# A change to a kernel

A Trainium2 kernel in raw Bass. Each change is traced through the code before it is run; then its result is given, and at the end why.

## The inputs

From the reference program:

~~~python
kernel_name = 'mk_seq_postln_d2_jaxref_r4_9a4b2d'
~~~

The reference program's inputs, by name, type and shape:

~~~text
L0_attn_x: float32 [2, 2048, 256]
L0_attn_rms1_w: float32 [256]
L0_attn_rms2_w: float32 [256]
L0_attn_in_proj_w: float32 [1024, 256]
L0_attn_conv_w: float32 [512, 4]
L0_attn_conv_b: float32 [512]
L0_attn_x_proj_w: float32 [48, 512]
L0_attn_dt_proj_w: float32 [512, 16]
L0_attn_dt_proj_b: float32 [512]
L0_attn_A_log: float32 [512, 16]
L0_attn_D_skip: float32 [512]
L0_attn_out_proj_w: float32 [256, 512]
L0_attn_fc1_w: float32 [512, 256]
L0_attn_fc1_b: float32 [512]
L0_attn_fc2_w: float32 [512, 512]
L0_attn_fc2_b: float32 [512]
L0_attn_fc3_w: float32 [256, 512]
L0_attn_fc3_b: float32 [256]
L0_ffn_Wr: float32 [256, 8]
L0_ffn_Wg: float32 [8, 256, 128]
L0_ffn_Wu: float32 [8, 256, 128]
L0_ffn_Wd: float32 [8, 128, 256]
L0_ffn_Sg: float32 [256, 256]
L0_ffn_Su: float32 [256, 256]
L0_ffn_Sd: float32 [256, 256]
L0_ffn_expert_bias: float32 [8]
L1_attn_Wq: float32 [256, 256]
L1_attn_Wk: float32 [256, 256]
L1_attn_Wv: float32 [256, 256]
L1_attn_Wo: float32 [256, 256]
L1_ffn_ln_g: float32 [256]
L1_ffn_ln_b: float32 [256]
L1_ffn_w_qkv_l: float32 [256, 1536]
L1_ffn_w_out_l: float32 [512, 256]
L1_ffn_null_q: float32 [256]
L1_ffn_rt_q: float32 [1, 256]
L1_ffn_rt_kv: float32 [1, 256]
L1_ffn_rms_g: float32 [256]
L1_ffn_w_q_h: float32 [256, 512]
L1_ffn_w_kv_h: float32 [256, 8, 128]
L1_ffn_null_kv: float32 [2, 8, 64]
L1_ffn_w_out_h: float32 [512, 256]
~~~

## The kernel

This version passes the check below. Parts that the changes do not touch are left out, as marked.

~~~python
import math
from contextlib import ExitStack
import concourse.bass as bass
from concourse import mybir
F32 = mybir.dt.float32
BF16 = mybir.dt.bfloat16
F32R = mybir.dt.float32r
I32 = mybir.dt.int32
U32 = mybir.dt.uint32
ALU = mybir.AluOpType
ACT = mybir.ActivationFunctionType
AXX = mybir.AxisListType.X
P = 128
D = 256
DH = D // P
# ... lines 16 to 18 left out
GT = 4
GN = GT * P
GROUPS = TOK // GN
# ... lines 22 to 38 left out
class Alloc:
# ... lines 40 to 45 left out
    def sb(self, name, shape, dt=F32):
        return self.ctx.enter_context(self.nc.sbuf_tensor(f"{self.tag}_{name}", shape, dt))
    def ps(self, name, shape=(P, GN), dt=F32):
        return self.ctx.enter_context(self.nc.psum_tensor(f"{self.tag}_{name}", list(shape), dt))
    def sem(self, name):
        self.sems.append(self.nc.alloc_semaphore(name=f"{self.tag}_{name}"))
# ... lines 52 to 100 left out
MB = DI // P
NS = 16
# ... lines 103 to 106 left out
RMS_EPS = 1e-6
# ... lines 108 to 114 left out
Q = 2 * NS
ON_PE, ON_DVE = 2, (0, 1, 3)
DR, SR, RR, CR = 6, 4, 4, 3
# ... lines 118 to 151 stand in the diff
    order = [("turn1", 0, k) for k in range(DH)] + [("conv", 0, ON_PE)] + [("rows", 0, 0), ("steps", 0, 0), ("steps", 0, 1)]
# ... lines 153 to 159 stand in the diff
def emptied(kind, i, k):
    return {"turn1": ("xT1_full", DH * i + k + 1), "project": ("u_out", MB * i + k + 1), "conv": ("conv_done", MB * (i - 1) + k + 1) if i else ("first_conv", 1), "rows": ("dbc_out", i + 1),
            "steps": ("dt_abs", MB * i + k + 1), "back": ("back_out", GT * i + k + 1),
            "mix": ("x1_full", GT * i + k + 1), "gates": ("z_out", GT * i + k + 1),
            "turn2": ("xT2_full", DH * i + k + 1), "hidden1": ("h1_done", HB * i + k + 1),
            "hidden2": ("h2_done", HB * i + k + 1), "out": ("y_out", GT * i + k + 1)}[kind]
def mamba_phase(nc, X, K, I):
    with ExitStack() as ctx:
# ... lines 168 to 184 left out
        xs1, xs2 = A.sb("xs1", [P, GT, D]), A.sb("xs2", [P, GT, D])
        xT1, xT2 = A.sb("xT1", [P, DH, GN]), A.sb("xT2", [P, DH, GN])
# ... lines 187 to 195 left out
        last = A.sb("last", [P, NS, MB])
        ss1, ss2, rstd1, rstd2 = (A.sb(n, [P, GT]) for n in ("ss1", "ss2", "rstd1", "rstd2"))
# ... lines 198 to 211 left out
        S = {n: A.sem(n) for n in (
            "x_first", "x_rest", "w_first", "w_in", "a_exp", "ln_raw", "ln_one", "a_neg", "made", "diags", "stat3", "root_in1", "root_in2", "root_in3",
            "squared1", "rstd1_done", "xs1_full", "xT1_full", "halo", "u_out", "opened", "conv_in", "conv_step", "first_taps", "first_conv", "first_abs", "first_ex", "first_w", "first_rest", "first_log", "first_log_full", "first_dt",
            "taps_made", "taps_stored", "conv_done", "u_full", "b_step", "b_split",
            "dbc_out", "rows_stored",
            "ramp_out", "dt_abs", "ex_done", "w_done", "one_off", "rest_done", "log_raw", "log_done", "log_full", "dt_done", "wdt_done", "w_moved",
# ... lines 218 to 243 left out
        LAST = GROUPS - 1
# ... lines 245 to 254 left out
        def _(sp):
# ... lines 256 to 301 left out
            for k in range(CR):
                for came in (b_in, c_in):
                    sp.wait_ge(came[k], 16 * len(range(k, Q * GROUPS, CR)))
        @block.gpsimd
        def _(pool):
# ... lines 307 to 316 left out
            def weigh(i, q):
                n = Q * i + q
# ... lines 319 to 322 left out
                                op=ALU.mult).then_inc(S["seen_full"], 1)
            def root(k, ss, rstd, i):
                pool.wait_ge(S["squared" + k], i + 1)
# ... lines 326 to 331 stand in the diff
                g.tensor_tensor(out=xi, in0=xi, in1=xs2[:, :, :], op=ALU.add).then_inc(S["x1_added"], 1)
            def finishes(i):
                pool.wait_ge(S["var3"], i + 1)
                since(pool, "x_done", GT * i)
                g.tensor_scalar(mv[:, :, 1], mv[:, :, 1], 1.0, LN_EPS, ALU.mult, ALU.add).then_inc(S["root_in3"], 1)
                g.tensor_scalar(shift3[:, :], mv[:, :, 0], -1.0, 0.0, ALU.mult, ALU.add).then_inc(S["root_in3"], 1)
                pool.wait_ge(S["root_in3"], 2 * i + 2)
                g.tensor_tensor(out=rstd3[:, :], in0=mv[:, :, 1], in1=K["neghalf"][:, :], op=ALU.pow).then_inc(S["rstd3_done"], 1)
                pool.wait_ge(S["rstd3_done"], i + 1)
                g.tensor_tensor(out=shift3[:, :], in0=shift3[:, :], in1=rstd3[:, :], op=ALU.mult).then_inc(S["shift3_done"], 1)
            def dt_rest(i, h):
                pool.wait_ge(S["one_off"], 2 * i + h)
                g.tensor_tensor(out=flat(ex[:, :, :]), in0=half(dt, h), in1=flat(ex[:, :, :]), op=ALU.subtract).then_inc(S["rest_done"], 1)
            def dt_log(i, h):
                pool.wait_ge(S["log_done"], 2 * i + h)
                pool.wait_ge(S["rest_done"], 2 * i + h + 1)
                g.tensor_tensor(out=flat(ln[:, :, :]), in0=flat(ln[:, :, :]), in1=flat(ex[:, :, :]), op=ALU.subtract).then_inc(S["log_full"], 1)
            def dt_sum(i, h):
                pool.wait_ge(S["log_full"], 2 * i + h + 1)
                g.tensor_tensor(out=half(dt, h), in0=flat(ramp[:, :, :]), in1=flat(ln[:, :, :]), op=ALU.add).then_inc(S["dt_done"], 1)
            def dt_weight(i, h):
                pool.wait_ge(S["dt_done"], 2 * i + h + 1)
                since(pool, "w_moved", 2 * (2 * i + h))
                g.tensor_tensor(out=flat(wdt[:, :, :]), in0=half(dt, h), in1=u_half(i, h), op=ALU.mult).then_inc(S["wdt_done"], 1)
            def body(i):
                one, two, front = i >= 1, i >= 2, i < LAST
                for q in range(Q):
                    weigh(i, q)
                    if q == 2:
                        dt_rest(i, 1)
                    if q == 3 and front:
                        root("1", ss1, rstd1, i + 1)
                    if q == 4:
                        dt_log(i, 1)
                    if q == 5:
# ... lines 367 to 396 stand in the diff
            t = nc.tensor
            pe.wait_ge(S["w_first"], FIRST)
            pe.wait_ge(S["made"], MADE)
# ... lines 400 to 407 left out
            def turn1(f, hh):
                pe.wait_ge(S["xs1_full"], f + 1)
                out = take("turn1", f, hh)
                for j in range(GT):
# ... lines 412 to 421 stand in the diff
                for hh in range(DH):
                    ins = t.matmul(opening(m)[:, :], w_in[:, hh, m * P:(m + 1) * P], xT1[:, hh, :], start=(hh == 0), stop=(hh == DH - 1))
                ins.then_inc(S["opened"], 1)
            def project(f, m):
                pe.wait_ge(S["xT1_full"], DH * (f + 1))
                out = take("project", f, m)
                for hh in range(DH):
                    ins = t.matmul(out[:, :], w_in[:, hh, m * P:(m + 1) * P], xT1[:, hh, :], start=(hh == 0), stop=(hh == DH - 1))
                fill(ins, "project", f, m)
            def conv(f, m):
# ... lines 432 to 447 left out
            def steps(f, m):
# ... lines 449 to 452 left out
            def back(i, j):
# ... lines 454 to 458 left out
            def mix(i, j):
# ... lines 460 to 464 left out
            def gates(i, j):
# ... lines 466 to 470 left out
            def hidden1(i, m):
                pe.wait_ge(S["xT2_full"], DH * (i + 1))
                out = take("hidden1", i, m)
                for hh in range(DH):
                    ins = t.matmul(out[:, :], w_fc1[:, hh, m * P:(m + 1) * P], xT2[:, hh, :], start=(hh == 0), stop=(hh == DH - 1))
                fill(ins, "hidden1", i, m)
            def hidden2(i, m):
                pe.wait_ge(S["h1_done"], HB * (i + 1))
                out = take("hidden2", i, m)
                for k in range(HB):
                    ins = t.matmul(out[:, :], w_fc2[:, k, m * P:(m + 1) * P], h1[:, k, :], start=(k == 0), stop=(k == HB - 1))
                fill(ins, "hidden2", i, m)
            def outputs(i, j):
# ... lines 484 to 509 left out
            def body(i):
                one, two, front = i >= 1, i >= 2, i < LAST
                for q in range(Q):
# ... lines 513 to 518 left out
                    for kind, j, k in step_units(i, q):
# ... lines 520 to 541 left out
                        if kind == "hidden2":
                            hidden2(j, k)
            turn1(0, 0)
            turn1(0, 1)
            for m in range(MB):
                first_project(m)
            conv(0, ON_PE)
            pe.wait_ge(S["diags"], MB)
            rows(0)
            steps(0, 0)
            steps(0, 1)
            pe.wait_ge(S["w_in"], LOADED)
            for i in range(GROUPS):
# ... lines 555 to 568 stand in the diff
                hidden1(LAST, m)
            for m in range(HB):
                hidden2(LAST, m)
            for j in range(GT):
                outputs(LAST, j)
        @block.scalar
        def _(act):
# ... lines 576 to 594 left out
            def turned1(f, hh):
                out = filled("turn1", f, hh)
                a.activation(xT1[:, hh, :], out[:, :], ACT.Copy, scale=rms1[:, hh:hh + 1]).then_inc(S["xT1_full"], 1)
            def halos(f):
# ... lines 599 to 602 left out
                a.activation(ubuf[:, :, 0:CONV - 1], ubuf[:, :, GN:GN + CONV - 1], ACT.Copy, scale=goes_on[:, f:f + 1]).then_inc(S["halo"], 1)
                act.wait_ge(S["halo"], f + 1)
            def projected(f, m):
                out = filled("project", f, m)
                a.activation(ubuf[:, m, CONV - 1:], out[:, :], ACT.Copy).then_inc(S["u_out"], 1)
            def first_projected(m):
                act.wait_ge(S["opened"], m + 1)
                out = opening(m)
                a.activation(ubuf[:, m, CONV - 1:], out[:, :], ACT.Copy).then_inc(S["u_out"], 1)
# ... lines 612 to 635 left out
            def conv_out(f, m):
                out = filled("conv", f, m)
                since(act, "dt_done", 2 * f)
                a.activation(pre(m // 2)[:, m % 2, :], out[:, :], ACT.Identity, bias=conv_b[:, m:m + 1]).then_inc(S["conv_done"], 1)
            def convolved(f):
                act.wait_ge(S["conv_done"], MB * f)
                since(act, "skipped", 2 * f - 1)
                since(act, "wdt_done", 2 * f - 1)
                a.preload_act_table_set("silu_and_others")
                for h in range(2):
                    a.activation(u_half(f, h), flat(pre(h)[:, :, :]), ACT.Silu).then_inc(S["u_full"], 1)
                a.preload_act_table_set(LN_SET)
            def rows_out(f):
                out = filled("rows", f, 0)
                a.activation(dbc, out[0:48, :], ACT.Copy).then_inc(S["dbc_out"], 1)
# ... lines 651 to 657 left out
            def steps_exp(f, h):
                n = 2 * f + h
                act.wait_ge(S["dt_abs"], 2 * (n + 1))
                a.activation(ex[:, :, :], ex[:, :, :], ACT.Exp, scale=-1.0).then_inc(S["ex_done"], 1)
# ... lines 662 to 672 left out
            def turned_back(i, j):
                out = filled("back", i, j)
                a.activation(gated[:, j, :], out[:, :], ACT.Copy).then_inc(S["back_out"], 1)
            def mixed(i, j):
                out = filled("mix", i, j)
                since(act, "x1_added", i)
                a.activation(xs2[:, j, :], out[:, 0:D], ACT.Copy).then_inc(S["x1_full"], 1)
            def squares2(i):
                act.wait_ge(S["x1_full"], GT * (i + 1))
                since(act, "rstd2_done", i)
                for j in range(GT):
                    ins = a.activation(xT2[:, j // 2, j % 2 * D:(j % 2 + 1) * D], xs2[:, j, :], ACT.Square, accum_out=ss2[:, j:j + 1])
                ins.then_inc(S["squared2"], 1)
            def scaled2(i):
                act.wait_ge(S["rstd2_done"], i + 1)
                act.wait_ge(S["x1_added"], i + 1)
# ... lines 689 to 694 stand in the diff
            def gates_out(i, j):
                out = filled("gates", i, j)
                a.activation(gz[:, j, :], out[:, :], ACT.Copy).then_inc(S["z_out"], 1)
            def gates(i):
# ... lines 699 to 702 left out
            def hidden1(i, m):
                out = filled("hidden1", i, m)
                a.activation(h1[:, m, :], out[:, :], ACT.Relu, bias=b_fc1[:, m:m + 1]).then_inc(S["h1_done"], 1)
            def hidden2(i, m):
                out = filled("hidden2", i, m)
                a.activation(h2[:, m, :], out[:, :], ACT.Relu, bias=b_fc2[:, m:m + 1]).then_inc(S["h2_done"], 1)
            def outputs(i, j):
                out = filled("out", i, j)
                a.activation(xg(i, j), out[:, 0:D], ACT.Copy).then_inc(S["y_out"], 1)
            def normalized(i, j):
                act.wait_ge(S["shift3_done"], i + 1)
                a.activation(xg(i, j), xg(i, j), ACT.Identity, scale=rstd3[:, j:j + 1], bias=shift3[:, j:j + 1]).then_inc(S["x_done"], 1)
# ... lines 715 to 720 left out
            def moves(i, h):
                n = Q * i + NS * h
                act.wait_ge(S["wdt_done"], 2 * i + h)
                for mm in range(2):
                    since(act, "drive_done", 2 * n - 1 + mm)
                    a.activation(weight[mm][:, :], wdt[:, mm, :], ACT.Copy).then_inc(S["w_moved"], 1)
            def decays(n):
# ... lines 728 to 732 left out
                for s in (2 * n, 2 * n + 1):
# ... lines 734 to 736 left out
                    a.activation(decay[s % DR][:, :], dt[:, m, :], ACT.Exp, scale=a_neg[:, m, k:k + 1]).then_inc(S["decay_done"], 1)
            def body(i):
                one, two, front = i >= 1, i >= 2, i < LAST
                for q in range(Q):
# ... lines 741 to 752 stand in the diff
                        steps_raw(i, 2)
                    if q == 1:
                        steps_raw(i, 3)
# ... lines 756 to 814 stand in the diff
            a.activation(a_neg[:, :, :], a_neg[:, :, :], ACT.Exp).then_inc(S["a_exp"], 1)
            act.wait_ge(S["made"], MADE)
            a.activation(ln_one[:, :], goes_on[:, 1:2], ACT.Ln).then_inc(S["ln_raw"], 1)
            act.wait_ge(S["a_exp"], 1)
            a.activation(a_neg[:, :, :], a_neg[:, :, :], ACT.Copy, scale=-1.0).then_inc(S["a_neg"], 1)
            act.wait_ge(S["ln_raw"], 1)
            a.activation(ln_one[:, :], ln_one[:, :], ACT.Copy, scale=-1.0).then_inc(S["ln_one"], 1)
# ... lines 822 to 831 left out
            act.wait_ge(S["a_neg"], 1)
            decays(0)
            decays(1)
# ... lines 835 to 856 stand in the diff
                outputs(LAST, j)
            for j in range(GT):
                normalized(LAST, j)
        @block.vector
        def _(dve):
# ... lines 862 to 864 left out
            def drives(s):
                n, mm = divmod(s, 2)
                i, q = divmod(n, Q)
                h = q // NS
                if q % NS == 0:
                    dve.wait_ge(S["w_moved"], 2 * (2 * i + h) + mm + 1)
                since(dve, "scan_done", s - 1)
                v.tensor_tensor(out=drive[mm][:, :], in0=weight[mm][:, :], in1=bs[n % CR][:, :], op=ALU.mult).then_inc(S["drive_done"], 1)
            def scans(s):
                n, mm = divmod(s, 2)
# ... lines 875 to 884 left out
            def gate(i, h):
                dve.wait_ge(S["seen_used"], Q * i + NS * (h + 1))
# ... lines 887 to 901 left out
            def statistic(i, j):
                dve.wait_ge(S["y_out"], GT * i + j + 1)
                v.bn_stats(stat[:, j, :], xg(i, j)).then_inc(S["stat3"], 1)
            def variances(i):
                dve.wait_ge(S["stat3"], GT * (i + 1))
                since(dve, "shift3_done", i)
                for j in range(GT):
                    ins = v.bn_aggr(mv[:, j, :], stat[:, j, :])
                ins.then_inc(S["var3"], 1)
            def body(i):
                one, two, front = i >= 1, i >= 2, i < LAST
                for q in range(Q):
                    for mm in range(2):
                        drives(2 * (Q * i + q) + mm)
                    for mm in range(2):
# ... lines 917 to 930 stand in the diff
                 .then_inc(S["first_rest"] if m == 0 else S["rest_done"], 1)
                dve.wait_ge(S["first_log"], m + 1)
                dve.wait_ge(S["first_rest"] if m == 0 else S["rest_done"], 1)
# ... lines 934 to 942 left out
            for m in range(MB):
                for k in range(CONV):
                    v.tensor_scalar(tap_of(m, k), K["ident"][:, :], conv_w[:, m, k:k + 1], None, ALU.mult).then_inc(S["taps_made"], 1)
            for m in range(MB):
                v.tensor_scalar(diag_skip[:, m, :], K["ident"][:, :], skip[:, m:m + 1], None, ALU.mult).then_inc(S["diags"], 1)
# ... lines 948 to 952 left out
            first_dt(1)
            bs_came(0)
# ... lines 955 to 963 stand in the diff
E = 8
FE = 128
# ... lines 966 to 971 left out
def moe_extras(i, n):
    found = []
# ... lines 974 to 988 left out
def moe_units():
    order = [("xT", 0, m) for m in range(DH)] + [("logit", 0, 0)]
# ... lines 991 to 1002 left out
def experts_block(nc, X, K, I, T):
    Wr, Wg, Wu, Wd, Sg, Su, Sd, expert_bias = K["experts"]
    with ExitStack() as ctx:
# ... lines 1006 to 1032 left out
        S = {n: A.sem(n) for n in (
            "thin_in", "ready", "w_cut", "w_high", "w_low", "xT_full", "x_cut", "x_high", "x_low", "logit_out", "route", "gap", "tanh", "weights", "rwT_out",
            "split", "rwp_full", "gated", "upped", "silued", "prod_done", "weighted", "h_cut", "h_high", "h_low", "downed", "out_copied0",
            "out_copied1", "y_done", "norm", "var_done", "root_in", "rstd_done", "offset_done", "x_done",
            "sel_made", "next_in", "made", "ones", "ones_in", "sx_full", "sq_high", "sq_low", "sk_high", "sk_low", "sv_full")}
# ... lines 1038 to 1045 left out
        MADE, LAST = 5, UNITS * (GROUPS - 1)
# ... lines 1047 to 1089 left out
        def _(pool):
# ... lines 1091 to 1102 left out
            def root(i):
                pool.wait_ge(S["var_done"], i + 1)
                since(pool, "x_done", GT * i)
                g.tensor_scalar(mv[:, :, 1], mv[:, :, 1], 1.0, LN_EPS, ALU.mult, ALU.add).then_inc(S["root_in"], 1)
                g.tensor_scalar(offset[:, :], mv[:, :, 0], -1.0, 0.0, ALU.mult, ALU.add).then_inc(S["root_in"], 1)
                pool.wait_ge(S["root_in"], 2 * i + 2)
                g.tensor_tensor(out=rstd[:, :], in0=mv[:, :, 1], in1=K["neghalf"][:, 0:GT], op=ALU.pow).then_inc(S["rstd_done"], 1)
                pool.wait_ge(S["rstd_done"], i + 1)
                g.tensor_tensor(out=offset[:, :], in0=offset[:, :], in1=rstd[:, :], op=ALU.mult).then_inc(S["offset_done"], 1)
# ... lines 1112 to 1242 left out
        def _(act):
# ... lines 1244 to 1254 left out
            def gates(q):
# ... lines 1256 to 1325 left out
        def _(dve):
# ... lines 1327 to 1404 left out
            def adds(i, b):
                src = filled("y", i, b)
                since(dve, "x_done", GT * i)
                v.tensor_tensor(out=y[:, 2 * b:2 * b + 2, :], in0=src[:, :].rearrange("p (a d) -> p a d", d=D),
                                in1=X[:, i * GT + 2 * b:i * GT + 2 * b + 2, :], op=ALU.add).then_inc(S["y_done"], 1)
            def variances(i):
# ... lines 1411 to 1467 left out
def slide_units():
    order = []
# ... lines 1470 to 1524 left out
def sliding_block(nc, X, K, I, T):
    with ExitStack() as ctx:
# ... lines 1527 to 1543 left out
        S = {n: A.sem(n) for n in (
            "made", "xT_full", "q_high", "q_low", "k_high", "k_low", "v_full",
            "scored", "maxed", "nm_full", "nm_in", "shifted", "exped", "chosen", "mixed", "U_full", "inverted", "mq_full", "mT_full",
            "y_done", "stat_done", "var_done", "root_in", "rstd_done", "offset_done", "x_done", "rt_in", "rated", "wqkv_in")}
# ... lines 1548 to 1556 left out
        through = lambda R: sum(1 if begins(k // ROUNDS) else 2 for k in range(R + 1))
# ... lines 1558 to 1597 left out
        def _(pool):
# ... lines 1599 to 1611 left out
            def root(n):
# ... lines 1613 to 1617 left out
                g.tensor_tensor(out=rstd[:, :], in0=mv[:, 1:2], in1=K["neghalf"][:, 0:1], op=ALU.pow).then_inc(S["rstd_done"], 1)
# ... lines 1619 to 1628 left out
        def _(pe):
# ... lines 1630 to 1704 left out
            def front(n):
# ... lines 1706 to 1710 left out
            def back(n):
# ... lines 1712 to 1716 left out
            def project(n):
# ... lines 1718 to 1817 left out
        def _(dve):
# ... lines 1819 to 1850 left out
            def scale(n):
# ... lines 1852 to 1857 left out
            def adds(n):
# ... lines 1859 to 1902 left out
HW = LH * DHD
HT = HW // P
# ... lines 1905 to 1925 left out
FIRST_DIGIT = ITERS - 1 - OPENING
# ... lines 1927 to 1932 left out
def light_ahead(R):
    found = []
# ... lines 1935 to 1945 left out
def light_norms(R):
    found = []
# ... lines 1948 to 1952 left out
def light_units():
    order = [("xT", 0, m) for m in range(DH)] + [("k", 0, m) for m in range(HT)] + [("q", 0, m) for m in range(HT)]
# ... lines 1955 to 1967 left out
LAST = BATCH * QT_ * PAIRS
def heavy_units():
    order = [("kvT", 0, hh) for hh in range(DH)] + [("qT", 0, hh) for hh in range(DH)] + [("kvT", 1, hh) for hh in range(DH)]
# ... lines 1971 to 1987 left out
def light_phase(nc, X, K, I, R, out):
    T = BT
    with ExitStack() as ctx:
# ... lines 1991 to 2008 left out
        stat2, mv2, rstd2, offset = A.sb("stat2", [P, 6]), A.sb("mv2", [P, 2]), A.sb("rstd2", [P, 1]), A.sb("offset", [P, 1])
# ... lines 2010 to 2013 left out
        ones, before = A.sb("ones", [P, P]), A.sb("before", [P, P])
# ... lines 2015 to 2033 left out
        Q = old[:, 3072:5120].rearrange("p (m t) -> p m t", m=HT)
        hy, ho = halves(old, 5120, 5632), halves(old, 5632, 6144)
        invs, mixed = (old[:, lo:lo + HW].rearrange("p (m q) -> p m q", q=P) for lo in (6144, 6656))
# ... lines 2037 to 2055 left out
        hscore, hturned, mix, extra = banks[2:5], banks[0:2], [outT, bank[0]], bank[1]
        small, totals, tally = ro[:, 0:PROBLEMS], ro[:, 4:4 + PROBLEMS], ro[:, 16:16 + 4 * PROBLEMS]
        tops, tri, tot = ro[0:PROBLEMS, P:2 * P], ro[:, 2 * P:2 * P + PROBLEMS * T], ro[:, 3 * P:3 * P + PROBLEMS * T]
        S = {n: A.sem(n) for n in (
            "thin_in", "w_in", "heavy_in", "staged", "spilled", "zeroed", "made", "route", "chain",
            "w_cut", "w_high", "w_low", "x_cut", "x_high", "x_low",
            "stat_done", "mv_done", "eps_done", "rstd_done", "xs_full", "xT_full", "q_full", "k_full", "v_full",
            "scored", "maxed", "qexped", "logged", "sh_step", "sh_full", "shT_full", "shifted", "exped", "mixed", "mT_full",
            "y_done", "z_done", "stat2_done", "mv2_done", "root_in", "rstd2_done", "offset_done", "o_done",
# ... lines 2065 to 2160 left out
        def _(pool):
# ... lines 2162 to 2168 left out
                g.tensor_tensor(out=rstd[:, a:a + 1], in0=mv[:, a, 1:2], in1=K["neghalf"][:, 0:1], op=ALU.pow).then_inc(S["rstd_done"], 1)
# ... lines 2170 to 2177 left out
            def root(n):
# ... lines 2179 to 2183 left out
                g.tensor_tensor(out=rstd2[:, :], in0=mv2[:, 1:2], in1=K["neghalf"][:, 0:1], op=ALU.pow).then_inc(S["rstd2_done"], 1)
# ... lines 2185 to 2214 left out
                g.tensor_tensor(out=hrstd2[:, :], in0=hmv2[:, 1:2], in1=K["neghalf"][:, 0:1], op=ALU.pow).then_inc(S["hrstd2_done"], 1)
# ... lines 2216 to 2236 left out
            g.tensor_tensor(out=rstd[:, :], in0=mv[:, :, 1], in1=K["neghalf"][:, 0:GT], op=ALU.pow).then_inc(S["rstd_done"], GT)
# ... lines 2238 to 2308 left out
        def _(pe):
# ... lines 2310 to 2351 left out
            def scores(R_):
                n, r = divmod(R_, 2)
                last = n if ends(n) else n + 1
# ... lines 2355 to 2871 left out
            def adds(n):
                src = filled("out", n, 0)
                if n >= 2:
                    dve.wait_ge(y_out[n % 2], 16 * (n // 2))
                since(dve, "z_done", n - 1)
                tt(out=y[n % 2][:, :], in0=src[:, 0:D], in1=xc(n), op=ALU.add).then_inc(S["y_done"], 1)
# ... lines 2878 to 3056 left out
            v.tensor_scalar(diag[:, :], K["ident"][0:PROBLEMS, 0:PROBLEMS], top[:, 0:1], None, ALU.mult).then_inc(S["max_diag"], 1)
# ... lines 3058 to 3200 left out
def program(nc, A, out):
    with ExitStack() as ctx:
        X = ctx.enter_context(nc.sbuf_tensor("X", [P, TILES, D], F32))
        K = {"ident": ctx.enter_context(nc.sbuf_tensor("ident", [P, P], F32)),
             "neghalf": ctx.enter_context(nc.sbuf_tensor("neghalf", [P, GT], F32))}
        with nc.sbuf_tensor("sel", [96, 32], BF16) as K["sel"]:
# ... lines 3207 to 3225 left out
~~~

## The check

Each version is built for the chip and then run in the instruction-level simulator with its race detector on. The run must end, and the outputs must be finite and agree with the reference within bounds. A version can fail by a data race, a semaphore race, a deadlock, NaN or inf, wrong values, a read of memory that it has not written, or a refusal by the build. The simulator fills memory that was never written with NaN and refuses most reads of bytes that still belong to an earlier tile. The race detector takes semaphore waits and drains, with what follows from them, as order. Queue order serves between TensorE's matmuls and transposes, except in the row-tile case below; on another engine it does not order a compute instruction's write after an earlier compute instruction's read, whatever the distance. It also counts as data races, when nothing orders them, two engines on one PSUM bank and 32-partition quadrant, reads included; two matmuls from different row tiles of one tiling mode into one bank and quadrant; and two Pool instructions in which different Q7 cores both read or both write the same 16 partitions, the cores being counted from each operand's start partition. A wait on an engine's compute instruction covers its earlier compute instructions. Most reads of SBUF or PSUM bytes last written under another tensor's name are refused, padding included.

## Change 1, to the kernel above

~~~diff
--- before.py
+++ after.py
@@ -118,34 +118,140 @@
 def step_units(i, q):
     one, two, front = 1 <= i, 2 <= i, i < GROUPS - 1
     found = []
-    if q in (0, 1):
-        found.append(("steps", i, 2 + q))
-    if q in (1, 2, 18) and two:
-        found.append(("out", i - 2, (1, 2, 18).index(q)))
-    if q in (3, 4, 5) and one:
-        found += [("back", i - 1, j) for j in ((0,), (1, 2), (3,))[q - 3]]
-    if q in (5, 6, 7, 8) and one:
-        found.append(("mix", i - 1, q - 5))
-    if q in (7, 8, 9, 10):
-        found.append(("gates", i, q - 7))
+    if q == 0:
+        found.append(("steps", i, 2))
+    if q == 1:
+        found.append(("steps", i, 3))
+    if q == 1 and two and i < GROUPS - 1:
+        found.append(("out", i - 2, 0))
+    if q == 1 and i == GROUPS - 1:
+        found.append(("out", i - 2, 0))
+    if q == 2 and two and i < GROUPS - 1:
+        found.append(("out", i - 2, 1))
+    if q == 2 and i == GROUPS - 1:
+        found.append(("out", i - 2, 1))
+    if q == 3 and one and i < GROUPS - 1:
+        found.append(("back", i - 1, 0))
+    if q == 3 and i == GROUPS - 1:
+        found.append(("back", i - 1, 0))
+    if q == 4 and one and i < GROUPS - 1:
+        found.append(("back", i - 1, 1))
+    if q == 4 and i == GROUPS - 1:
+        found.append(("back", i - 1, 1))
+    if q == 4 and one and i < GROUPS - 1:
+        found.append(("back", i - 1, 2))
+    if q == 4 and i == GROUPS - 1:
+        found.append(("back", i - 1, 2))
+    if q == 5 and one and i < GROUPS - 1:
+        found.append(("back", i - 1, 3))
+    if q == 5 and i == GROUPS - 1:
+        found.append(("back", i - 1, 3))
+    if q == 5 and one and i < GROUPS - 1:
+        found.append(("mix", i - 1, 0))
+    if q == 5 and i == GROUPS - 1:
+        found.append(("mix", i - 1, 0))
+    if q == 6 and one and i < GROUPS - 1:
+        found.append(("mix", i - 1, 1))
+    if q == 6 and i == GROUPS - 1:
+        found.append(("mix", i - 1, 1))
+    if q == 7 and one and i < GROUPS - 1:
+        found.append(("mix", i - 1, 2))
+    if q == 7 and i == GROUPS - 1:
+        found.append(("mix", i - 1, 2))
+    if q == 7:
+        found.append(("gates", i, 0))
+    if q == 8 and one and i < GROUPS - 1:
+        found.append(("mix", i - 1, 3))
+    if q == 8 and i == GROUPS - 1:
+        found.append(("mix", i - 1, 3))
+    if q == 8:
+        found.append(("gates", i, 1))
+    if q == 9:
+        found.append(("gates", i, 2))
+    if q == 10:
+        found.append(("gates", i, 3))
     if q == 10 and front:
-        found += [("turn1", i + 1, k) for k in range(DH)]
-    if q in (11, 12, 13, 14) and front:
-        found.append(("project", i + 1, q - 11))
-    if q in (13, 15, 16, 17) and front:
-        found.append(("conv", i + 1, (13, 15, 16, 17).index(q)))
-    if q == 19 and one:
-        found += [("turn2", i - 1, k) for k in range(DH)]
+        found.append(("turn1", i + 1, 0))
+    if q == 10 and front:
+        found.append(("turn1", i + 1, 1))
+    if q == 11 and front:
+        found.append(("project", i + 1, 0))
+    if q == 11 and i == GROUPS - 1:
+        found.append(("turn2", i - 1, 0))
+    if q == 11 and i == GROUPS - 1:
+        found.append(("turn2", i - 1, 1))
+    if q == 12 and front:
+        found.append(("project", i + 1, 1))
+    if q == 12 and i == GROUPS - 1:
+        found.append(("hidden1", i - 1, 0))
+    if q == 13 and front:
+        found.append(("project", i + 1, 2))
+    if q == 13 and front:
+        found.append(("conv", i + 1, 0))
+    if q == 13 and i == GROUPS - 1:
+        found.append(("hidden1", i - 1, 1))
+    if q == 14 and front:
+        found.append(("project", i + 1, 3))
+    if q == 14 and i == GROUPS - 1:
+        found.append(("hidden1", i - 1, 2))
+    if q == 15 and front:
+        found.append(("conv", i + 1, 1))
+    if q == 15 and i == GROUPS - 1:
+        found.append(("hidden1", i - 1, 3))
+    if q == 15 and i == GROUPS - 1:
+        found.append(("out", i - 2, 2))
+    if q == 16 and front:
+        found.append(("conv", i + 1, 2))
+    if q == 16 and i == GROUPS - 1:
+        found.append(("out", i - 2, 3))
+    if q == 17 and front:
+        found.append(("conv", i + 1, 3))
+    if q == 17 and i == GROUPS - 1:
+        found.append(("hidden2", i - 1, 0))
+    if q == 18 and two and i < GROUPS - 1:
+        found.append(("out", i - 2, 2))
+    if q == 18 and i == GROUPS - 1:
+        found.append(("hidden2", i - 1, 1))
+    if q == 19 and one and i < GROUPS - 1:
+        found.append(("turn2", i - 1, 0))
+    if q == 19 and one and i < GROUPS - 1:
+        found.append(("turn2", i - 1, 1))
+    if q == 19 and i == GROUPS - 1:
+        found.append(("hidden2", i - 1, 2))
     if q == 20 and front:
         found.append(("rows", i + 1, 0))
+    if q == 20 and i == GROUPS - 1:
+        found.append(("hidden2", i - 1, 3))
+    if q == 21 and one and i < GROUPS - 1:
+        found.append(("hidden1", i - 1, 0))
+    if q == 21 and two and i < GROUPS - 1:
+        found.append(("out", i - 2, 3))
     if q == 22 and front:
-        found += [("steps", i + 1, m) for m in range(2)]
-    if q in (21, 22, 23, 24) and one:
-        found.append(("hidden1", i - 1, q - 21))
-    if q == 21 and two:
-        found.append(("out", i - 2, 3))
-    if q in (26, 27, 28, 30) and one:
-        found.append(("hidden2", i - 1, (26, 27, 28, 30).index(q)))
+        found.append(("steps", i + 1, 0))
+    if q == 22 and front:
+        found.append(("steps", i + 1, 1))
+    if q == 22 and one and i < GROUPS - 1:
+        found.append(("hidden1", i - 1, 1))
+    if q == 22 and i == GROUPS - 1:
+        found.append(("out", i - 1, 0))
+    if q == 23 and one and i < GROUPS - 1:
+        found.append(("hidden1", i - 1, 2))
+    if q == 23 and i == GROUPS - 1:
+        found.append(("out", i - 1, 1))
+    if q == 24 and one and i < GROUPS - 1:
+        found.append(("hidden1", i - 1, 3))
+    if q == 24 and i == GROUPS - 1:
+        found.append(("out", i - 1, 2))
+    if q == 25 and i == GROUPS - 1:
+        found.append(("out", i - 1, 3))
+    if q == 26 and one and i < GROUPS - 1:
+        found.append(("hidden2", i - 1, 0))
+    if q == 27 and one and i < GROUPS - 1:
+        found.append(("hidden2", i - 1, 1))
+    if q == 28 and one and i < GROUPS - 1:
+        found.append(("hidden2", i - 1, 2))
+    if q == 30 and one and i < GROUPS - 1:
+        found.append(("hidden2", i - 1, 3))
     return found
 def bank_turns():
     last = GROUPS - 1
@@ -153,7 +259,7 @@
     for i in range(GROUPS):
         for q in range(Q):
             order += step_units(i, q)
-    order += [("out", last - 1, 0)] + [(kind, last, j) for pair in ((0, 1), (2, 3)) for kind in ("back", "mix") for j in pair] + [("out", last - 1, j) for j in range(1, GT)]
+    order += [(kind, last, j) for pair in ((0, 1), (2, 3)) for kind in ("back", "mix") for j in pair]
     order += [("turn2", last, k) for k in range(DH)] + [("hidden1", last, m) for m in range(HB)] + [("hidden2", last, m) for m in range(HB)]
     order += [("out", last, j) for j in range(GT)]
     return {unit: (k % 2, k // 2, order[k - 2] if k >= 2 else None) for k, unit in enumerate(order)}
@@ -326,6 +432,11 @@
                 g.tensor_scalar(ss[:, :], ss[:, :], 1.0 / D, RMS_EPS, ALU.mult, ALU.add).then_inc(S["root_in" + k], 1)
                 pool.wait_ge(S["root_in" + k], i + 1)
                 g.tensor_tensor(out=rstd[:, :], in0=ss[:, :], in1=K["neghalf"][:, :], op=ALU.pow).then_inc(S[f"rstd{k}_done"], 1)
+            def last_root(j):
+                pool.wait_ge(S["squared2"], LAST + j + 1)
+                g.tensor_scalar(ss2[:, j:j + 1], ss2[:, j:j + 1], 1.0 / D, RMS_EPS, ALU.mult, ALU.add).then_inc(S["root_in2"], 1)
+                pool.wait_ge(S["root_in2"], LAST + j + 1)
+                g.tensor_tensor(out=rstd2[:, j:j + 1], in0=ss2[:, j:j + 1], in1=K["neghalf"][:, 0:1], op=ALU.pow).then_inc(S["rstd2_done"], 1)
             def adds(i):
                 pool.wait_ge(S["x1_full"], GT * (i + 1))
                 xi = X[:, i * GT:(i + 1) * GT, :]
@@ -367,30 +478,39 @@
                         dt_sum(i, 1)
                     if q == 6:
                         dt_weight(i, 1)
-                    if q == 10 and one:
+                    if q == 10 and one and i < LAST:
                         root("2", ss2, rstd2, i - 1)
+                    if q == 10 and i == LAST:
+                        root("2", ss2, rstd2, i - 1)
+                    if q == 10 and one and i < LAST:
                         adds(i - 1)
+                    if q == 10 and i == LAST:
+                        adds(i - 1)
+                    if q == 20 and i == LAST:
+                        finishes(i - 2)
+                    if q == 24 and front:
+                        dt_rest(i + 1, 0)
+                    if q == 26 and front:
+                        dt_log(i + 1, 0)
+                    if q == 27 and front:
+                        dt_sum(i + 1, 0)
+                    if q == 28 and front:
+                        dt_weight(i + 1, 0)
+                    if q == 29 and two and i < LAST:
+                        finishes(i - 2)
+                    if q == 30 and i == LAST:
+                        finishes(i - 1)
                     if q == 10 and i == 0:
                         pool.wait_ge(S["w_in"], LOADED)
                         with nc.allow_low_precision(reason="three parts hold every bit"):
                             split3(Steps(pool, S["b_step"]), g, b_fc3, b_rest, h2[0:1, 0, 0:D], b_rows, 1).then_inc(S["b_split"], 1)
                         pool.wait_ge(S["b_split"], 1)
-                    if q == 29 and two:
-                        finishes(i - 2)
-                    if front and q == 24:
-                        dt_rest(i + 1, 0)
-                    if front and q == 26:
-                        dt_log(i + 1, 0)
-                    if front and q == 27:
-                        dt_sum(i + 1, 0)
-                    if front and q == 28:
-                        dt_weight(i + 1, 0)
             root("1", ss1, rstd1, 0)
             for i in range(GROUPS):
                 body(i)
-            root("2", ss2, rstd2, LAST)
+            for j in range(GT):
+                last_root(j)
             adds(LAST)
-            finishes(LAST - 1)
             finishes(LAST)
         @block.tensor
         def _(pe):
@@ -412,10 +532,11 @@
                     ins = t.transpose(out[:, j * P:(j + 1) * P], xs1[:, j, hh * P:(hh + 1) * P], K["ident"][:, :])
                 fill(ins, "turn1", f, hh)
             def turn2(i, hh):
-                pe.wait_ge(S["xs2_full"], i + 1)
+                rows_ = xs1 if i == LAST else xs2
                 out = take("turn2", i, hh)
                 for j in range(GT):
-                    ins = t.transpose(out[:, j * P:(j + 1) * P], xs2[:, j, hh * P:(hh + 1) * P], K["ident"][:, :])
+                    pe.wait_ge(S["xs2_full"], i + 1 + (j if i == LAST else 0))
+                    ins = t.transpose(out[:, j * P:(j + 1) * P], rows_[:, j, hh * P:(hh + 1) * P], K["ident"][:, :])
                 fill(ins, "turn2", i, hh)
             def first_project(m):
                 pe.wait_ge(S["xT1_full"], DH)
@@ -555,14 +676,11 @@
                 body(i)
             sums(Q * GROUPS - 2)
             sums(Q * GROUPS - 1)
-            outputs(LAST - 1, 0)
             for pair in ((0, 1), (2, 3)):
                 for j in pair:
                     back(LAST, j)
                 for j in pair:
                     mix(LAST, j)
-            for j in range(1, GT):
-                outputs(LAST - 1, j)
             turn2(LAST, 0)
             turn2(LAST, 1)
             for m in range(HB):
@@ -689,6 +807,15 @@
                 for j in range(GT):
                     ins = a.activation(xs2[:, j, :], xs2[:, j, :], ACT.Copy, scale=rstd2[:, j:j + 1])
                 ins.then_inc(S["xs2_full"], 1)
+            def last_square(j):
+                act.wait_ge(S["x1_full"], GT * LAST + j + 1)
+                if j == 0:
+                    act.wait_ge(S["rstd2_done"], LAST)
+                a.activation(xT2[:, j // 2, j % 2 * D:(j % 2 + 1) * D], xs2[:, j, :], ACT.Square, accum_out=ss2[:, j:j + 1])\
+                 .then_inc(S["squared2"], 1)
+            def last_scaled(j):
+                act.wait_ge(S["rstd2_done"], LAST + j + 1)
+                a.activation(xs1[:, j, :], xs2[:, j, :], ACT.Copy, scale=rstd2[:, j:j + 1]).then_inc(S["xs2_full"], 1)
             def turned2(i, hh):
                 out = filled("turn2", i, hh)
                 a.activation(xT2[:, hh, :], out[:, :], ACT.Copy, scale=rms2[:, hh:hh + 1]).then_inc(S["xT2_full"], 1)
@@ -741,12 +868,12 @@
                     n = Q * i + q
                     if n:
                         keeps(n - 1)
-                    if q == NS - 1:
+                    if q == 15:
                         moves(i, 1)
-                    if q == Q - 1 and front:
-                        moves(i + 1, 0)
                     if q == 17:
                         gates(i)
+                    if q == 31 and front:
+                        moves(i + 1, 0)
                     if n + 2 < Q * GROUPS:
                         decays(n + 2)
                     if q == 0:
@@ -756,59 +883,156 @@
                         steps_exp(i, 1)
                     if q == 2 and front:
                         squares1(i + 1)
+                    if q == 2 and two and i < LAST:
+                        outputs(i - 2, 0)
+                    if q == 2 and i == LAST:
+                        outputs(i - 2, 0)
                     if q == 3:
                         steps_log(i, 1)
+                    if q == 3 and two and i < LAST:
+                        outputs(i - 2, 1)
+                    if q == 3 and i == LAST:
+                        outputs(i - 2, 1)
                     if q == 4 and front:
                         scaled1(i + 1)
-                    if q in (2, 3) and two:
-                        outputs(i - 2, q - 2)
-                    if q in (4, 5, 6) and one:
-                        for j in ((0,), (1, 2), (3,))[q - 4]:
-                            turned_back(i - 1, j)
-                    if q in (6, 7, 8, 9) and one:
-                        mixed(i - 1, q - 6)
-                    if q == 9 and one:
+                    if q == 4 and one and i < LAST:
+                        turned_back(i - 1, 0)
+                    if q == 4 and i == LAST:
+                        turned_back(i - 1, 0)
+                    if q == 5 and one and i < LAST:
+                        turned_back(i - 1, 1)
+                    if q == 5 and i == LAST:
+                        turned_back(i - 1, 1)
+                    if q == 5 and one and i < LAST:
+                        turned_back(i - 1, 2)
+                    if q == 5 and i == LAST:
+                        turned_back(i - 1, 2)
+                    if q == 6 and one and i < LAST:
+                        turned_back(i - 1, 3)
+                    if q == 6 and i == LAST:
+                        turned_back(i - 1, 3)
+                    if q == 6 and one and i < LAST:
+                        mixed(i - 1, 0)
+                    if q == 6 and i == LAST:
+                        mixed(i - 1, 0)
+                    if q == 7 and one and i < LAST:
+                        mixed(i - 1, 1)
+                    if q == 7 and i == LAST:
+                        mixed(i - 1, 1)
+                    if q == 8 and one and i < LAST:
+                        mixed(i - 1, 2)
+                    if q == 8 and i == LAST:
+                        mixed(i - 1, 2)
+                    if q == 8:
+                        gates_out(i, 0)
+                    if q == 9 and one and i < LAST:
+                        mixed(i - 1, 3)
+                    if q == 9 and i == LAST:
+                        mixed(i - 1, 3)
+                    if q == 9 and one and i < LAST:
                         squares2(i - 1)
-                    if q in (8, 9, 10, 11):
-                        gates_out(i, q - 8)
-                    if q == 12 and one:
-                        scaled2(i - 1)
+                    if q == 9 and i == LAST:
+                        squares2(i - 1)
+                    if q == 9:
+                        gates_out(i, 1)
+                    if q == 10:
+                        gates_out(i, 2)
+                    if q == 11:
+                        gates_out(i, 3)
                     if q == 11 and front:
                         turned1(i + 1, 0)
                         turned1(i + 1, 1)
+                    if q == 12 and one and i < LAST:
+                        scaled2(i - 1)
+                    if q == 12 and i == LAST:
+                        scaled2(i - 1)
                     if q == 12 and front:
                         halos(i + 1)
-                    if q in (12, 13, 14, 15) and front:
-                        projected(i + 1, q - 12)
-                    if q in (14, 16, 17, 18) and front:
-                        conv_out(i + 1, (14, 16, 17, 18).index(q))
-                    if q == 18 and front:
-                        convolved(i + 1)
-                    if q == 19 and two:
-                        outputs(i - 2, 2)
-                    if q == 20 and one:
+                        projected(i + 1, 0)
+                    if q == 12 and i == LAST:
                         turned2(i - 1, 0)
                         turned2(i - 1, 1)
+                    if q == 13 and front:
+                        projected(i + 1, 1)
+                    if q == 13 and i == LAST:
+                        hidden1(i - 1, 0)
+                    if q == 14 and front:
+                        projected(i + 1, 2)
+                        conv_out(i + 1, 0)
+                    if q == 14 and i == LAST:
+                        hidden1(i - 1, 1)
+                    if q == 15 and front:
+                        projected(i + 1, 3)
+                    if q == 15 and i == LAST:
+                        hidden1(i - 1, 2)
+                    if q == 16 and front:
+                        conv_out(i + 1, 1)
+                    if q == 16 and i == LAST:
+                        hidden1(i - 1, 3)
+                        outputs(i - 2, 2)
+                    if q == 17 and front:
+                        conv_out(i + 1, 2)
+                    if q == 17 and i == LAST:
+                        outputs(i - 2, 3)
+                    if q == 18 and front:
+                        conv_out(i + 1, 3)
+                        convolved(i + 1)
+                    if q == 18 and i == LAST:
+                        hidden2(i - 1, 0)
+                    if q == 19 and two and i < LAST:
+                        outputs(i - 2, 2)
+                    if q == 19 and i == LAST:
+                        hidden2(i - 1, 1)
+                    if q == 20 and one and i < LAST:
+                        turned2(i - 1, 0)
+                        turned2(i - 1, 1)
+                    if q == 20 and i == LAST:
+                        hidden2(i - 1, 2)
                     if q == 21 and front:
                         rows_out(i + 1)
-                    if q == 22 and one:
+                    if q == 21 and i == LAST:
+                        hidden2(i - 1, 3)
+                    if q == 22 and one and i < LAST:
                         hidden1(i - 1, 0)
-                    if q == 22 and two:
+                    if q == 22 and two and i < LAST:
                         outputs(i - 2, 3)
                     if q == 22 and front:
                         steps_raw(i + 1, 0)
                     if q == 23 and front:
                         steps_raw(i + 1, 1)
                         steps_exp(i + 1, 0)
+                    if q == 23 and one and i < LAST:
+                        hidden1(i - 1, 1)
+                    if q == 23 and i == LAST:
+                        outputs(i - 1, 0)
+                    if q == 24 and one and i < LAST:
+                        hidden1(i - 1, 2)
+                    if q == 24 and i == LAST:
+                        outputs(i - 1, 1)
                     if q == 25 and front:
                         steps_log(i + 1, 0)
-                    if q in (23, 24, 25) and one:
-                        hidden1(i - 1, q - 22)
-                    if q in (27, 28, 29, 31) and one:
-                        hidden2(i - 1, (27, 28, 29, 31).index(q))
-                    if q == Q - 1 and two:
+                    if q == 25 and one and i < LAST:
+                        hidden1(i - 1, 3)
+                    if q == 25 and i == LAST:
+                        outputs(i - 1, 2)
+                    if q == 26 and i == LAST:
                         for j in range(GT):
                             normalized(i - 2, j)
+                        outputs(i - 1, 3)
+                    if q == 27 and one and i < LAST:
+                        hidden2(i - 1, 0)
+                    if q == 28 and one and i < LAST:
+                        hidden2(i - 1, 1)
+                    if q == 29 and one and i < LAST:
+                        hidden2(i - 1, 2)
+                    if q == 31 and one and i < LAST:
+                        hidden2(i - 1, 3)
+                    if q == 31 and two and i < LAST:
+                        for j in range(GT):
+                            normalized(i - 2, j)
+                    if q == 31 and i == LAST:
+                        for j in range(GT):
+                            normalized(i - 1, j)
             squares1(0)
             scaled1(0)
             act.wait_ge(S["w_first"], FIRST)
@@ -835,22 +1059,21 @@
             act.wait_ge(S["w_in"], LOADED)
             for i in range(GROUPS):
                 body(i)
-            outputs(LAST - 1, 0)
             for pair in ((0, 1), (2, 3)):
                 for j in pair:
                     turned_back(LAST, j)
+                if pair[0]:
+                    last_scaled(0)
+                    last_scaled(1)
                 for j in pair:
                     mixed(LAST, j)
-            squares2(LAST)
-            for j in range(1, GT):
-                outputs(LAST - 1, j)
-            scaled2(LAST)
+                    last_square(j)
+            last_scaled(2)
+            last_scaled(3)
             turned2(LAST, 0)
             turned2(LAST, 1)
             for m in range(HB):
                 hidden1(LAST, m)
-            for j in range(GT):
-                normalized(LAST - 1, j)
             for m in range(HB):
                 hidden2(LAST, m)
             for j in range(GT):
@@ -917,14 +1140,40 @@
                         if mm == 1 and Q * i + q + 1 < Q * GROUPS:
                             bs_came(Q * i + q + 1)
                         scans(2 * (Q * i + q) + mm)
-                        if one and (q, mm) == (2, 0):
+                        if (q, mm) == (2, 0) and one:
                             gate(i - 1, 1)
+                        if (q, mm) == (5, 0) and two and i < LAST:
+                            statistic(i - 2, 0)
+                        if (q, mm) == (5, 0) and i == LAST:
+                            statistic(i - 2, 0)
+                        if (q, mm) == (6, 0) and two and i < LAST:
+                            statistic(i - 2, 1)
+                        if (q, mm) == (6, 0) and i == LAST:
+                            statistic(i - 2, 1)
                         if (q, mm) == (18, 0):
                             gate(i, 0)
-                        if two and (q, mm) in ((5, 0), (6, 0), (21, 0), (24, 0)):
-                            statistic(i - 2, (5, 6, 21, 24).index(q))
-                        if two and (q, mm) == (24, 1):
+                        if (q, mm) == (18, 0) and i == LAST:
+                            statistic(i - 2, 2)
+                        if (q, mm) == (19, 0) and i == LAST:
+                            statistic(i - 2, 3)
+                        if (q, mm) == (19, 1) and i == LAST:
                             variances(i - 2)
+                        if (q, mm) == (21, 0) and two and i < LAST:
+                            statistic(i - 2, 2)
+                        if (q, mm) == (24, 0) and two and i < LAST:
+                            statistic(i - 2, 3)
+                        if (q, mm) == (24, 1) and two and i < LAST:
+                            variances(i - 2)
+                        if (q, mm) == (26, 0) and i == LAST:
+                            statistic(i - 1, 0)
+                        if (q, mm) == (27, 0) and i == LAST:
+                            statistic(i - 1, 1)
+                        if (q, mm) == (28, 0) and i == LAST:
+                            statistic(i - 1, 2)
+                        if (q, mm) == (29, 0) and i == LAST:
+                            statistic(i - 1, 3)
+                        if (q, mm) == (30, 0) and i == LAST:
+                            variances(i - 1)
             def first_dt(m):
                 dve.wait_ge(S["first_w"], m + 1)
                 v.scalar_tensor_tensor(out=ex[:, m, :], in0=ln[:, m, :], scalar=neg_one[:, :], in1=ex[:, m, :], op0=ALU.add, op1=ALU.subtract)\
@@ -955,9 +1204,6 @@
             for i in range(GROUPS):
                 body(i)
             gate(LAST, 1)
-            for j in range(GT):
-                statistic(LAST - 1, j)
-            variances(LAST - 1)
             for j in range(GT):
                 statistic(LAST, j)
             variances(LAST)
~~~

### Trace

1. The hunks, in order.
- `step_units`: unrolled, with a separate timetable for i = LAST (turn2 at q 11, hidden1 at 12-15, out(i-2,2..3) at 15-16, hidden2 at 17-20, out(i-1,·) at 22-25). Touches the two turn banks.
- `bank_turns`: out(LAST-1,·) leaves the tail.
- Pool: `last_root(j)` on columns of ss2 and rstd2; `finishes(i-2)` at q 20 and `finishes(i-1)` at q 30 of LAST; in the tail, four roots and then `adds(LAST)`.
- PE: `turn2` reads xs1 for LAST and waits xs2_full per tile; the tail loses outputs(LAST-1,·).
- ACT: `last_square`, `last_scaled` (xs1), a new body timetable and tail.
- DVE: statistic and variances of LAST-2 move earlier, and those of LAST-1 enter the body.

2. Groups before LAST. q 5 gives back 3, mix 0; q 7 gives mix 2, gates 0; q 10 gives gates 3, turn1 0, 1, as before. At q 22 the old list put steps before hidden1(1), and the new one does too. At q 21 hidden1(0) still precedes out(3). ACT at q 22 keeps hidden1(0), outputs(3), steps_raw. This part is a rewriting only.

3. Do PE and ACT agree at LAST? PE order is gates 3, turn2 0, 1, hidden1 0-3, out(i-2,2), out(i-2,3), hidden2 0-3, out(i-1,0..3). ACT empties gates at 8-11, turn2 at 12, hidden1 at 13-16, outputs 2 at 16, outputs 3 at 17, hidden2 at 18-21, outputs(i-1) at 23-26. The sequences match. `emptied` counts for y_out stay consecutive: GT*(LAST-2)+1..4, then GT*(LAST-1)+1..4. The tail starts with back(LAST,0) in both lists, so bank parity comes from the same table.

4. Can PE hang at q 11 in turn2(LAST-1)? It needs xs2_full = LAST from `scaled2` at ACT q 12. That needs rstd2_done and x1_added from Pool q 10, which need squared2 and x1_full from ACT q 9; these need mix units issued by PE at q 8. After the first, the printed links all point backwards. The ring waits inside weigh, sums and scans are partly left out, but the tail shows sums trailing by two steps, so PE holds only late sums here.

5. Are h1, h2 and xT2 overwritten too soon? ACT's hidden1(LAST-1,0) writes h1 at q 13; the last reader before it, mix(LAST-1,3) through `gated = h1`, was emptied by ACT at q 9. ACT writes h2 from q 18; outputs(LAST-2,3) was emptied at q 17. xT2 is rewritten by `last_square` after hidden1(LAST-1,3) was emptied at q 16. Each WAR is covered by a `filled` wait.

6. DVE stat: statistic(LAST-1,0) at (26,0) writes stat[:,0,:] after variances(LAST-2) read it at (19,1). Its y_out comes from ACT q 23, ahead of the normalized(LAST-2) at q 26, so the old path through shift3_done is gone for tile 0. Does anything else order it? `drives` waits `since(dve, "scan_done", s - 1)` every step. For s near 2(Q*i+25) that names a scan issued after (19,1), and a wait on an engine's compute instruction covers its earlier compute instructions. Ordered.

7. mv and rstd3. variances(LAST-1) waits shift3_done LAST-1, given by finishes(LAST-2) at Pool q 20. finishes(LAST-1) waits var3 LAST from (30,0) and x_done GT*(LAST-1) from ACT q 26. Normalized(LAST-1) at ACT q 31 waits shift3_done LAST. Cycle? DVE (30,0) needs y_out from ACT q 26, which needs Pool q 20, which needs DVE (19,1), which needs ACT q 17 for y_out of tile 3. decays(19) is also issued at ACT q 17, before outputs. No cycle. The final finishes(LAST) waits x_done GT*LAST, already issued at q 31.

8. Split root counts. Before the tail squared2 = root_in2 = rstd2_done = xs2_full = LAST. last_square(j) raises squared2 to LAST+j+1; last_root(j) waits exactly that, then root_in2 LAST+j+1; last_scaled(j) waits rstd2_done LAST+j+1; turn2 waits xs2_full LAST+1+j. Columns of ss2 and rstd2 are disjoint between j. ss2's first overwrite waits rstd2_done LAST. rstd2[:,0] is written after squared2 LAST+1, which covers scaled2(LAST-1) on ACT. `K["neghalf"][:, 0:1]` is [P,1] on Pool in SBUF, and SBUF is legal for that engine.

9. last_scaled(0) sits between turned_back(LAST,3) and mixed(LAST,2). Pool reaches last_root(0) after its body without needing mixed 2; `adds(LAST)` comes after all roots. PE mix 2 takes the bank of back 2, already emptied. No hang.

10. xs1 as the destination: its last printed reader is turn1(LAST) in group LAST-1, emptied by ACT at q 11. PE tiles j read xs1[:,j] only after xs2_full LAST+1+j. xT2: the square results are overwritten by turned2(LAST), which follows last_scaled(3), whose rstd2_done implies Pool saw every square.

11. The lost wait. `scaled2` waited `x1_added` i+1; `last_scaled` does not. For xs2 this is sound, since it is only read now. What of X? ACT's `outputs(LAST, j)` writes xg, and `adds(LAST)` writes X on Pool after the roots. rstd2_done covers the roots, not the later adds. Since y_out is a plain Copy of PSUM into X, any residual must enter in the PE `outputs`, whose body is left out. Whether it waits x1_added itself cannot be seen. The printed lines show no x1_added wait for LAST; if PE `outputs` has none, X is a race on every schedule.

12. ACT order and tables: the added instructions are Copy and Square. The Trainium skill on ScalarE table sets says cheap functions recur in every set and that the back end places loads, so values stay right. PSUM: only ACT and PE use the turn banks, with take and filled between them.

13. Weighing: bank order, counts, stat reuse and hang chains close. The riskiest new access is X in outputs(LAST,·) against adds(LAST), closed only if the omitted PE `outputs` waits for its own operand. The move to xs1 and the adds placed after the roots fit such a wait. The forecast leans to a pass, with a data race as the alternative.

Verdict before the run: it passes the check (chance of passing: 62 in 100).

### Result

The version passed the check. It also gave the right result on a Trainium2 chip.

## Why change 1 passed

A near version failed with a data race:

~~~text
RaceCondition: Single-core race (core 0)
WRITE(ma_h2) without proper synchronization with prior op READ(ma_h2) which is PE instruction #3009, but this WRITE is only synchronized with PE instructions through #3008.
Prior Instruction I-6557 :  PE Matmult wait:S[ma_h1_done]>=28 out=[dt.float32@ma_bank0_set:[[512, 128], [1, 256]]] in=[dt.float32@ma_w_fc3_set:[[1024, 128], [1, 256]], dt.float32@ma_h2_set+256:[[2048, 128], [1, 128]]] start_tensor_calc=True stop_tensor_calc=False tile_size=(128, 128) tile_position=(0, 0) 
[cut]
~~~

From that version to this one (the hunks that bear on the fault; 2 others are left out):

~~~diff
--- before.py
+++ after.py
@@ -199,6 +199,10 @@
     if q == 15 and i == GROUPS - 1:
         found.append(("hidden1", i - 1, 3))
+    if q == 15 and i == GROUPS - 1:
+        found.append(("out", i - 2, 2))
     if q == 16 and front:
         found.append(("conv", i + 1, 2))
+    if q == 16 and i == GROUPS - 1:
+        found.append(("out", i - 2, 3))
     if q == 17 and front:
         found.append(("conv", i + 1, 3))
@@ -206,6 +210,4 @@
         found.append(("hidden2", i - 1, 0))
     if q == 18 and two and i < GROUPS - 1:
-        found.append(("out", i - 2, 2))
-    if q == 18 and i == GROUPS - 1:
         found.append(("out", i - 2, 2))
     if q == 18 and i == GROUPS - 1:
@@ -219,6 +221,4 @@
     if q == 20 and front:
         found.append(("rows", i + 1, 0))
-    if q == 20 and i == GROUPS - 1:
-        found.append(("out", i - 2, 3))
     if q == 20 and i == GROUPS - 1:
         found.append(("hidden2", i - 1, 3))
@@ -970,6 +970,9 @@
                     if q == 16 and i == LAST:
                         hidden1(i - 1, 3)
+                        outputs(i - 2, 2)
                     if q == 17 and front:
                         conv_out(i + 1, 2)
+                    if q == 17 and i == LAST:
+                        outputs(i - 2, 3)
                     if q == 18 and front:
                         conv_out(i + 1, 3)
@@ -980,5 +983,4 @@
                         outputs(i - 2, 2)
                     if q == 19 and i == LAST:
-                        outputs(i - 2, 2)
                         hidden2(i - 1, 1)
                     if q == 20 and one and i < LAST:
@@ -990,5 +992,4 @@
                         rows_out(i + 1)
                     if q == 21 and i == LAST:
-                        outputs(i - 2, 3)
                         hidden2(i - 1, 3)
                     if q == 22 and one and i < LAST:
~~~

In group LAST the tail work is pulled forward, so ACT could overwrite `h2` for group LAST-1 while PE still needs it for `out` of LAST-2. The version that passed avoids this: `step_units` puts `("out", i - 2, 2)` at q 15 and `("out", i - 2, 3)` at q 16, ahead of `("hidden2", i - 1, 0)` at q 17. ACT's `filled("hidden2", i, m)` therefore waits on a PE matmul issued after every reader of the old `h2`. By the check's rule, a wait on an engine's compute instruction covers its earlier compute instructions. ACT has also taken `outputs(i - 2, 3)` at q 17, before its first write at q 18.

The near version issued `hidden2` tile 0 before out tiles 2 and 3. Its message names a read at `ma_h2_set+256`, which is block 0, columns 256 to 383, so token tile 2. The wait `h1_done>=28` equals HB*6+3+1 with HB = 4, the emptying of `hidden1(6, 3)`. That unit stands two places before `out(5, 2)` in the near order, so LAST is 7. The unsafe write is likely ACT's Relu in `hidden2(6, 0)`, ordered only through PE #3008, just before reader #3009. The message names the WAR pair's read; the writer's id is cut.

The trace in hindsight. The forecast was right. Step 5 decided it: "ACT writes h2 from q 18; outputs(LAST-2,3) was emptied at q 17" is the order the near version lacked. Step 13 ranked X as the riskiest access, while the near run shows `h2` as a place where this timetable did break. Step 11 rested on the left-out body of PE `outputs`; the pass settles its doubt for the simulator, since no race between `adds(LAST)` and `outputs(LAST, j)` was reported, and the chip run gave right values. Steps 4, 6, 9 and 12 leaned in part on left-out ring waits, `since`, `take` and `filled`.

To carry over. When a software-pipelined timetable is compressed, check for each single-buffered tile such as `h2` that the last PE reader of the old group is issued before the PE instruction whose completion lets ACT write the new group.
